# A change to a kernel

A Trainium2 kernel in raw Bass. Each change is traced through the code before it is run; then its result is given, and at the end why.

## The inputs

From the reference program:

~~~python
kernel_name = 'mk_gps_d1_gnn_r8_18a735'
~~~

The reference program's inputs, by name, type and shape:

~~~text
x: float32 [6250, 256]
src: int32 [100000]
dst: int32 [100000]
L0_gnn_W: float32 [256, 256]
L0_gnn_a_src: float32 [8, 32]
L0_gnn_a_dst: float32 [8, 32]
L0_gnn_gamma: float32 [256]
L0_gnn_beta: float32 [256]
L0_mix_w_qkv: float32 [768, 256, 5]
L0_mix_bn_gamma: float32 [768]
L0_mix_bn_beta: float32 [768]
L0_mix_w_dw: float32 [768, 1, 5]
L0_mix_w_pw: float32 [768, 32, 1]
L0_mix_w_res: float32 [256, 512, 1]
L0_mix_b_res: float32 [256]
L0_ffn_attention_mask: float32 [8, 1, 1, 512]
L0_ffn_wr: float32 [256, 1]
L0_ffn_br: float32 [1]
L0_ffn_w1: float32 [256, 1024]
L0_ffn_b1: float32 [1024]
L0_ffn_w2: float32 [1024, 256]
L0_ffn_b2: float32 [256]
~~~

## The kernel

This version passes the check below. Parts that the changes do not touch are left out, as marked.

~~~python
from contextlib import ExitStack
import numpy as np
import concourse.bass as bass
from concourse import mybir
F32 = mybir.dt.float32
I32 = mybir.dt.int32
BF16 = mybir.dt.bfloat16
ALU = mybir.AluOpType
ACT = mybir.ActivationFunctionType
P = 128
N = 6250
D = 256
KD = D // P
E = 100000
H = 8
HD = D // H
ROW = HD + 2
TAB = H * ROW
SUM = H * (HD + 1)
NT = -(-N // P)
BLK = 4
NB = -(-NT // BLK)
NTP = NB * BLK
NC = 16
# ... lines 25 to 27 left out
NTL = NC * NS
# ... lines 29 to 31 left out
RB = NS * P * NC
# ... lines 33 to 45 left out
    def __init__(self, sem, per, by=1, before=0):
        self.sem, self.per, self.by, self.before = sem, per, by, before
    def value(self, i, c):
        return (i * self.per + (self.before + c)) * self.by
    def wait(self, eng, i, c):
        eng.wait_ge(self.sem, self.value(i, c))
    def wait_before(self, eng, i, c):
        if not (isinstance(i, int) and i == 0):
            eng.wait_ge(self.sem, ((i - 1) * self.per + (self.before + c)) * self.by)
class Chain:
    def __init__(self, eng, sem):
        self.eng, self.sem, self.base, self.k = eng, sem, 0, 0
# ... lines 58 to 69 left out
    def do(self, ins):
        self.step(ins)
        self.done()
# ... lines 73 to 77 left out
def build(nc, A, out):
    with ExitStack() as ctx:
        def sb(name, shape, dt=F32):
            return ctx.enter_context(nc.sbuf_tensor(name, shape, dt))
        def sem(name):
            return ctx.enter_context(nc.semaphore(name))
# ... lines 84 to 91 left out
        sums_d = dram("sums_d", [RB + 2 * NC + 1, TAB])
        refs_d = dram("refs_d", [P, 2])
        pb = [ctx.enter_context(nc.psum_tensor(f"bank{i}", [P, 512], F32)) for i in range(8)]
# ... lines 95 to 100 left out
        nt_pack = sb("nt_pack", [1, NTL // 4], I32)
        tau_i = sb("tau_i", [1, NX], I32)
        nodecol = sb("nodecol", [P, NX])
        node_row = sb("node_row", [P, NT + 1], I32)
        end_row = sb("end_row", [P, 1], I32)
        end_ok = sb("end_ok", [P, 1])
        end_same = sb("end_same", [P, 2 * NC])
# ... lines 108 to 113 left out
        r1 = sb("r1", [P, (NT + 1) * TAB])
# ... lines 115 to 119 left out
            def take(self, *shape, dt=F32):
                n = int(np.prod(shape))
                v = self.region[:, self.at:self.at + n]
                self.at += n
                if dt != F32:
                    v = v.bitcast(dt)
                if len(shape) == 2:
                    v = v.rearrange("p (a b) -> p a b", b=shape[1])
                elif len(shape) == 3:
                    v = v.rearrange("p (a b c) -> p a b c", b=shape[1], c=shape[2])
                return v
# ... lines 131 to 133 left out
def prologue(nc, ctx, sem, L):
    A, pb, ident, ones, xn, sc = L["A"], L["pb"], L["ident"], L["ones"], L["xn"], L["sc"]
# ... lines 136 to 138 left out
    area = L["Area"](L["ring"])
# ... lines 140 to 161 left out
    area = L["Area"](L["rS"])
# ... lines 163 to 174 left out
    area = L["Area"](L["sde"])
# ... lines 176 to 215 left out
    with nc.Block() as block:
        @block.sync
        def _(sp):
            sp.dma_start(first_i, A["first"].to_broadcast([P, NTL])).then_inc(edge_in, 16)
# ... lines 220 to 223 left out
            for k in range(KD):
                sp.dma_start(W_sb[:, k, 0:SUM].rearrange("p (h r) -> p h r", r=HD + 1)[:, :, 1:HD + 1],
                             A["W"].rearrange("(k p) (h d) -> k p h d", p=P, d=HD)[k]).then_inc(w_in, 16)
            for j, name in enumerate(("a_src", "a_dst")):
                sp.dma_start(a_sb[:, j, :], A[name].to_broadcast([P, D])).then_inc(w_in, 16)
            sp.dma_start(end_i[0:E2, :], A["ends"]).then_inc(end_in, 16)
            sp.dma_start(endrow_i, A["end_nodes"][:, 1:E2 + 1].to_broadcast([P, E2])).then_inc(end_in, 16)
            sp.dma_start(endseq_i[0:H, :], A["end_nodes"].to_broadcast([H, E2 + 2])).then_inc(end_in, 16)
# ... lines 232 to 240 left out
            sp.dma_start(L["sums_d"][RB:ZROW + 1, :], A["zeros"]).then_inc(written, 16)
# ... lines 242 to 248 left out
            sp.wait_ge(written, 16 * (H + 4))
            sp.wait_ge(stored.sem, TURNS * 16)
        @block.gpsimd
        def _(g):
# ... lines 253 to 264 left out
            for t in range(NT + 1):
                g.indirect_dma_start(out=marks[:, t, :], out_offset=None, in_=L["marks_d"],
                                     in_offset=bass.IndirectOffsetOnAxis(ap=gidx[:, t:t + 1], axis=0)).then_inc(marks_in, 16)
# ... lines 268 to 271 left out
        def _(v):
# ... lines 273 to 299 left out
            v.sem_inc(index_set, 1)
# ... lines 301 to 317 left out
            ch.step(vec.tensor_scalar(L["end_same"][e, :], endrow[e, :], end[e, 0:1], None, ALU.is_equal))
# ... lines 319 to 348 left out
            four = nt_f[0:1, :].rearrange("p (k j) -> p k j", j=4)
# ... lines 350 to 354 left out
            ch.step(vec.tensor_copy(L["nt_pack"][0:1, :], pack_f[0:1, :]))
# ... lines 356 to 400 left out
            def body(i, more=True):
                if more:
                    normalise(i + 2)
                for u in range(U):
# ... lines 405 to 411 left out
                    nc.vector.tensor_copy(sd[:, bass.ds(t, 1), :],
                                          q[:, SUM:SUM + H].rearrange("p (o h) -> p o h", o=1)).then_inc(proj_out.sem, 1)
# ... lines 414 to 451 left out
            ch.do(vec.tensor_copy(L["node_row"][:, :], row))
            v.sem_inc(index_set, 1)
        @block.scalar
        def _(s):
            s.wait_ge(var_ready, 1)
            nc.scalar.activation(sc[:, 4, :], sc[:, 3, :], ACT.Sqrt).then_inc(std_ready, 1)
            def rows(i):
                for u in range(U):
# ... lines 460 to 462 left out
                    nc.scalar.activation(xr[:, u, :], xn[:, bass.ds(t, 1), :].rearrange("p o d -> p (o d)"),
                                         ACT.Copy).then_inc(xr_ready.sem, 1)
            def body(i, last=False):
                if not last:
                    rows(i + 1)
                for u in range(U):
                    xT_ready.wait(s, i, u + 1)
                    proj_ready.wait_before(s, i, u + 1)
                    nc.scalar.activation(xnT[:, u, :], T_bank[u][:, 0:D], ACT.Copy).then_inc(xT_out.sem, 1)
# ... lines 472 to 475 left out
        def _(pe):
# ... lines 477 to 514 left out
def row_moments(nc, ch, stats, sc, T=NTP):
# ... lines 516 to 524 left out
class Mix:
    def __init__(self, nc, sem, L):
        self.nc, self.L = nc, L
        self.pb, self.sc, self.xn = L["pb"], L["sc"], L["xn"]
        self.ident, self.ones = L["ident"][:, :], L["ones"][:, :]
        area = L["Area"](L["rS"])
# ... lines 531 to 539 left out
        area = L["Area"](L["r1"])
# ... lines 541 to 551 left out
        area = L["Area"](L["ring"][:, 3 * NC * TAB:4 * NC * TAB])
# ... lines 553 to 579 left out
        self.ksum, self.o1 = c("ksum", 4), c("o1", 4)
# ... lines 581 to 585 left out
    def loads(self, sp):
# ... lines 587 to 589 left out
        sp.dma_start(self.brow, A["b_res"].to_broadcast([P, D])).then_inc(self.w_in, 16)
# ... lines 591 to 599 left out
    def dve_start(self, ch, between):
        sc, v, pb = self.sc, self.nc.vector, self.pb
# ... lines 602 to 657 left out
        v.sem_inc(self.xn_free, 1)
# ... lines 659 to 682 left out
        v.sem_inc(self.bn_set, 1)
# ... lines 684 to 692 left out
    def pe_start(self, pe, between):
        mm, pb, ones = self.nc.tensor.matmul, self.pb, self.ones
# ... lines 695 to 706 left out
        def gram(i, us=range(BLK)):
            for u in us:
                self.hc_ready.wait(pe, i, u + 1)
                first = isinstance(i, int) and i == 0 and u == 0
                for k in range(KD):
                    ins = mm(pb[1 + k][:, k * P:D], self.hrow0[:, u, k * P:(k + 1) * P], self.hrow0[:, u, k * P:D],
# ... lines 713 to 722 left out
        for m in range(KD):
            for j in range(2):
                if m:
                    pe.wait_ge(self.prod_ready, j + 1)
                for k in range(KD):
                    ins = mm(pb[3 + j][:, 0:NQ // 2], self.cov[:, k, m * P:(m + 1) * P],
# ... lines 729 to 732 left out
        for c in range(QC):
            for k in range(KD):
                mm(pb[5][:, c:c + 1], self.prod[:, k, c * P:(c + 1) * P], ones[:, 0:1], start=k == 0, stop=k == KD - 1)
            for k in range(KD):
                ins = mm(pb[5][:, 8 + c:9 + c], self.wq[:, k, c * P:(c + 1) * P], self.mucol[:, k:k + 1], start=k == 0,
# ... lines 738 to 744 left out
    def by_row(self, ch, bank, out):
        v, d = self.nc.vector, self.scale_diag.rearrange("p (j n) -> p j n", n=P)
        ch.do(v.tensor_tensor(d, self.pb[bank][:, :].rearrange("p (j n) -> p j n", n=P),
                              self.ident.unsqueeze(1).to_broadcast([P, BLK, P]), ALU.mult))
        return v.reduce_sum(out, d, mybir.AxisListType.X)
    def more(self, i):
        return not isinstance(i, int) or i < NB - 1
    def pe_slot(self, pe, i, q, hook):
        hook(0)
        if q < 2:
            if self.more(i):
                self.pe_a(pe, i + 1, q, hook)
            else:
                if q == 0:
                    self.o1.wait(pe, i, 4)
                    self.spread_scale(pe, i)
# ... lines 761 to 767 left out
    def pe_a(self, pe, b, q, hook):
        mm, tr, pb = self.nc.tensor.matmul, self.nc.tensor.transpose, self.pb
# ... lines 770 to 782 left out
        for n in range(3 * q, 3 * q + 3):
            if n >= 2:
                self.mm_out.wait(pe, b, n - 1)
            c = self.order[n]
# ... lines 787 to 799 stand in the diff
        mm, pb = self.nc.tensor.matmul, self.pb
        if self.more(b):
# ... lines 802 to 804 left out
        def last_map(ms):
            self.o_ready.wait(pe, b, ms[-1] + 1)
            for j in range(BLK):
                for m in ms:
                    ins = mm(pb[1 + j // 2][:, (j % 2) * D:(j % 2 + 1) * D], self.ob[:, m, j * P:(j + 1) * P],
# ... lines 810 to 820 left out
    def pe_b(self, pe, b, hook):
        mm, pb = self.nc.tensor.matmul, self.pb
# ... lines 823 to 827 left out
        def key_sum(j, count):
            self.mm_out.wait(pe, b, count)
            if j >= 1:
                self.o1.wait(pe, b, j)
            mm(pb[0][:, :], self.blk, self.hp[:, 2 + j % 2, :], start=True, stop=True).then_inc(self.ksum.sem, 1)
        self.o_read.wait_before(pe, b, 1)
        key_sum(0, 2)
        for n in range(QC, 2 * QC):
# ... lines 836 to 839 left out
            mm(self.bank(n), self.pwbd[:, c, :], self.hp[:, c, :], start=True, stop=True).then_inc(self.mm_ready.sem, 1)
# ... lines 841 to 852 left out
    def spread_scale(self, pe, b):
        self.diag.wait(pe, b, 1)
        self.nc.tensor.matmul(self.pb[0][:, :], self.ones, self.scale_diag, start=True, stop=True).then_inc(self.spread.sem, 1)
    def act_slot(self, s, i, q, hook):
        hook(0)
        if q < 2:
            if self.more(i):
                self.act_a(s, i + 1, q, hook)
            else:
                if q == 0:
                    self.roots(s, i)
# ... lines 864 to 868 left out
            self.act_b(s, i + 1, hook)
        hook(3)
# ... lines 871 to 882 stand in the diff
            c = self.order[n]
            self.mm_ready.wait(s, b, n + 1)
# ... lines 885 to 894 left out
    def act_f(self, s, b, hook):
# ... lines 896 to 909 left out
        for j in range(BLK):
# ... lines 911 to 913 left out
            act(self.sq[:, 0, 0:D], self.fxb[:, j, :], ACT.Square,
                accum_out=self.sc[:, 9, bass.ds(4 * b + j, 1)]).then_inc(self.fx_sq.sem, 1)
        s.dma_start(self.L["fx_d"][bass.ds(4 * b, BLK), :, :].rearrange("t p d -> p t d"),
                    self.fxb).then_inc(self.fx_stored.sem, 16)
    def act_b(self, s, b, hook):
# ... lines 919 to 922 left out
        for n in range(QC, 2 * QC):
            k, c = n - QC, self.order[n - QC]
            if k == 4:
                for j in range(2):
                    act(self.vb[:, j, :], self.hp[:, 4 + j, :], ACT.Copy)
# ... lines 928 to 930 left out
            elif isinstance(b, int) and b == 0:
# ... lines 932 to 937 left out
            act(dst, self.bank(n), ACT.Copy if c >= 4 else ACT.Relu).then_inc(self.mm_out.sem, 1)
            if k in (1, 3):
                hook(1 + k // 2)
    def roots(self, s, b):
        self.sums_read.wait(s, b, 1)
        self.nc.scalar.activation(self.col[:, 0:2, :], self.col[:, 4:6, :], ACT.Sqrt).then_inc(self.root.sem, 1)
    def dve_slot(self, v, ch, i, q, hook):
# ... lines 945 to 951 left out
        elif self.more(i):
            self.dve_b(v, ch, i + 1, hook)
            if not isinstance(i, int) or i < NB - 2:
# ... lines 955 to 962 left out
    def dve_b(self, v, ch, b, hook):
        vec, pb = self.nc.vector, self.pb
# ... lines 965 to 967 left out
        v.sem_inc(self.s1_read.sem, 1)
        for j in range(4):
# ... lines 970 to 973 left out
            vec.tensor_tensor(self.ob[:, j, :], x, pb[0][:, :], ALU.mult).then_inc(self.o1.sem, 1)
            if j in (1, 2):
                hook(j)
    def dve_c(self, v, ch, b, q, hook):
        vec, pb = self.nc.vector, self.pb
        n1, n2, scale, t, r = (self.col[:, j, :] for j in (0, 1, 3, 6, 7))
        if q == 0:
# ... lines 981 to 983 left out
            ch.do(vec.reciprocal(n1, n1))
# ... lines 985 to 988 left out
            ch.do(vec.reciprocal(n2, n2))
            ch.do(vec.tensor_tensor(t, t, n2, ALU.mult))
            ch.do(vec.tensor_tensor(scale, scale, t, ALU.mult))
            vec.tensor_tensor(self.scale_diag.rearrange("p (j n) -> p j n", n=P),
                              self.ident.unsqueeze(1).to_broadcast([P, BLK, P]),
                              scale.unsqueeze(2).to_broadcast([P, BLK, P]), ALU.mult).then_inc(self.diag.sem, 1)
# ... lines 995 to 1000 left out
        ch.do(vec.tensor_tensor(val, val, pb[0][:, :].unsqueeze(1).to_broadcast([P, 2, 512]), ALU.mult))
# ... lines 1002 to 1005 left out
        for m in range(2):
            ch.do(vec.reciprocal(val[:, m, :], val[:, m, :]))
# ... lines 1008 to 1010 left out
    def dve_f(self, v, ch, b, hook):
        vec, pb = self.nc.vector, self.pb
# ... lines 1013 to 1021 left out
        ch.do(vec.reciprocal(n3, n3))
# ... lines 1023 to 1034 left out
def edges_and_mix(nc, ctx, sem, L):
    A, pb, ident, ones, sc = L["A"], L["pb"], L["ident"], L["ones"], L["sc"]
    iota_f, pcol, rank, nodecol, src_sb = (L[k] for k in ("iota_f", "pcol", "rank", "nodecol", "src_sb"))
# ... lines 1038 to 1044 stand in the diff
    pair = small.at
    dstb = small.take(NC * P // 2, dt=BF16)
    S = small.take(2 * 4, P).rearrange("p (u e) n -> p u e n", u=2)
    st = small.take(NC * P // 2, dt=BF16).rearrange("p (t e) -> p t e", e=P)
    mask = small.take(P + 1)
    score, pre, top, w, edge = (small.take(P) for _ in range(5))
# ... lines 1051 to 1053 left out
    ends_pre, ends_top, ends_w = (small.take(2 * NC) for _ in range(3))
    end_w8 = small.take(H)
    assert small.at <= 8600
# ... lines 1057 to 1063 stand in the diff
    row_in = [Count(sem(f"row_in{q}"), NC, 16) for q in range(4)]
    sums_stored = [Count(sem(f"sums_stored{q}"), 1, 16) for q in range(4)]
    dst_in, mask_in = Count(sem("dst_in"), 4, 16), Count(sem("mask_in"), 4, 16)
# ... lines 1067 to 1070 left out
    carry_in = [Count(sem(f"carry_in{k}"), 4, 16) for k in range(4)]
    S_built, msg_ready = Count(sem("S_built"), 16), Count(sem("msg_ready"), 16)
    summed, sum_out = Count(sem("summed"), 4 * NC), Count(sem("sum_out"), 4 * NC)
# ... lines 1074 to 1083 stand in the diff
        body(0)
        with eng.Fori(1, TA - 1) as i:
            body(i)
        body(TA - 1)
    def before_end(i, q, ahead):
        return not isinstance(i, int) or 4 * i + q + ahead < NS
    def values(x):
        return x.rearrange("p c (h r) -> p (c h) r", r=ROW)[:, :, 1:ROW]
    with nc.Block() as block:
        @block.sync
        def _(sp):
            def load_dst(g):
                sp.dma_start(dstb, L["rel_dst_d"].rearrange("(g c) e -> g (c e)", c=NC)[bass.ds(g, 1), :]
                             .to_broadcast([P, NC * P])).then_inc(dst_in.sem, 16)
            def load_mask(g):
                sp.dma_start(mask, L["mask_d"].rearrange("(g c) h e -> g (c h) e", c=NC)[bass.ds(g, 1), :, :]
                             .rearrange("o p e -> (o p) e")).then_inc(mask_in.sem, 16)
            def load_x(b):
                sp.dma_start(MIX.xin, L["xn_d"][bass.ds(BLK * b, BLK), :, :].rearrange("t p d -> p t d"))\
# ... lines 1103 to 1117 left out
            def body(i):
                for q in steps(i):
                    g, n = 4 * i + q, (q + 1) % 4
                    for k in range(4):
                        if before_end(i, q, 1):
                            sum_out.wait(sp, i, q * NC + max(4 * (k + 1), 5))
# ... lines 1124 to 1131 left out
                    if q == 0 and (not isinstance(i, int) or i < NB - 2):
# ... lines 1133 to 1139 left out
            sp.wait_ge(end_chain, REFS)
            sp.dma_start(L["refs_d"], refs).then_inc(end_chain, 16)
            sp.wait_ge(end_chain, REFS_STORED)
            sp.dma_start(ends[0:H, :].rearrange("h (c k) -> h c k", k=2),
# ... lines 1144 to 1149 stand in the diff
            def gather(g):
                q = g % 4
                if g >= 4:
                    sums_stored[q].wait(g_, g // 4 - 1, 1)
                    for k in range(4):
                        carry_in[k].wait(g_, 0, g - 3)
                for c in range(NC):
                    t = g * NC + c
                    g_.indirect_dma_start(out=rows[:, q, c, :], out_offset=None, in_=L["table_d"],
                                          in_offset=bass.IndirectOffsetOnAxis(ap=src_sb[:, t:t + 1], axis=0))\
# ... lines 1160 to 1162 left out
            g_.wait_ge(x_used, 3)
            def extra(n):
                t = g_.value_load(L["tau_i"][0:1, bass.ds(n, 1)], min_val=0, max_val=NTL - 1)
                if not (isinstance(n, int) and n == 0):
                    g_.wait_ge(x_added, n)
                nc.gpsimd.tensor_tensor(sde[:, bass.ds(t, 1), :], sde[:, bass.ds(t, 1), :], MIX.xsum[:, bass.ds(n, 1), :],
                                        ALU.add).then_inc(x_added, 1)
            extra(0)
            with g_.Fori(1, NX) as n:
                extra(n)
            gather(2)
            g_.wait_ge(x_added, NX)
            g_.wait_ge(MIX.bn_set, 1)
            for g in range(3, NS):
                gather(g)
            for g in range(NS - 4, NS):
                sums_stored[g % 4].wait(g_, g // 4, 1)
# ... lines 1180 to 1194 stand in the diff
            vec = nc.vector
            def extra_rows():
                for j in range(3):
                    v.wait_ge(x_dst_in[j], 16 * NC)
                    vec.tensor_tensor(st[:, :, :], x_dst[j].rearrange("p (t e) -> p t e", e=P),
                                      nodecol[:, j * NC:(j + 1) * NC].unsqueeze(2).to_broadcast([P, NC, P]),
# ... lines 1201 to 1206 left out
                    v.sem_inc(x_used, 1)
            def one_hot(i, q):
                dst_in.wait(v, i, q + 1)
                if not (isinstance(i, int) and i == 0 and q == 0):
# ... lines 1211 to 1213 left out
            def scores(i, q, at):
                row_in[at % 4].wait(v, i if q < 4 else i + 1, NC)
                parts_ready.wait(v, i, q + 1)
                e = edge.rearrange("p (t h) -> p t h", h=H)
                ch.do(vec.tensor_tensor(e, rows[:, at % 4, :, :].rearrange("p c (h r) -> p c h r", r=ROW)[:, :, :, 0],
# ... lines 1219 to 1221 left out
                ch.do(vec.tensor_tensor(e, e, sde[:, bass.ds((4 * i + q) * NC, NC), :], ALU.add))
                vec.scalar_tensor_tensor(edge, edge, 0.2, edge, ALU.mult, ALU.max).then_inc(edge_ready.sem, 1)
            def running_max(i, q):
# ... lines 1225 to 1227 left out
                if not (isinstance(i, int) and i == 0 and q == 0):
# ... lines 1229 to 1232 left out
                if not (isinstance(i, int) and i == 0 and q == 0):
                    wT_ready.wait(v, i, q)
                vec.tensor_tensor(w, score, top, ALU.subtract).then_inc(shifted.sem, 1)
            def one_hot_sum(i, k):
                u = k % 2
                if k >= 2:
                    summed.wait(v, i, 4 * (k - 1))
                else:
                    summed.wait_before(v, i, 4 * (4 * 4 + k - 1))
                vec.tensor_tensor(S[:, u, :, :], iota_f[:, :].unsqueeze(1).to_broadcast([P, 4, P]),
                                  rank[:, bass.ds(i * 4 * NC + 4 * k, 4)].unsqueeze(2).to_broadcast([P, 4, P]),
                                  ALU.is_equal).then_inc(S_built.sem, 1)
            def messages(i, q, k):
                if k == 0:
                    wT_ready.wait(v, i, q + 1)
                if not (isinstance(i, int) and i == 0 and q == 0):
                    carry_in[k].wait(v, i, q)
                m = values(rows[:, q % 4, 4 * k:4 * k + 4, :])
                vec.tensor_tensor(m, m, wT[:, 4 * k * H:4 * (k + 1) * H].unsqueeze(2).to_broadcast([P, 4 * H, HD + 1]),
# ... lines 1252 to 1261 left out
            one_hot_sum(0, 0)
# ... lines 1263 to 1265 left out
            def body(i, per):
                ch.turn(i, per)
# ... lines 1268 to 1275 stand in the diff
                        if k == 0 and before_end(i, q, 2):
                            one_hot(i, q + 2)
# ... lines 1278 to 1288 left out
            ch.do(vec.reduce_sum(refs[:, 0:1], hist, mybir.AxisListType.X))
            vec.tensor_copy(refs[:, 1:2], top[:, P - 1:P]).then_inc(end_chain, 1)
            for q in (2, 3):
                MIX.dve_slot(v, ch, TA - 1, q, lambda k: None)
            e8, m8 = slice(0, H), L["end_mask"]
            v.wait_ge(end_chain, ENDS_IN)
# ... lines 1295 to 1297 left out
            vec.tensor_tensor(ends_w[e8], ends[e8], ends_top[e8], ALU.subtract).then_inc(end_chain, 1)
            v.wait_ge(end_chain, TURNED)
            n = slice(0, 2 * NC)
            ch.step(vec.memset(end_sums, 0.0))
            ch.do(vec.tensor_scalar(end_w8[n], X[n, 0:H], L["end_ok"][n, 0:1], None, ALU.mult))
            v.wait_ge(end_rows_in, 16)
            m = end_rows.rearrange("p (h r) -> p h r", r=ROW)[:, :, 1:ROW]
            vec.tensor_tensor(m, m, end_w8[n].unsqueeze(2).to_broadcast([2 * NC, H, HD + 1]), ALU.mult)\
                .then_inc(end_chain, 1)
        @block.scalar
        def _(s):
            act = nc.scalar.activation
            def extra_dst():
                for n in range(NX):
                    t = s.value_load(L["tau_i"][0:1, n:n + 1], min_val=0, max_val=NTL - 1)
                    s.dma_start(x_dst[n // NC][:, (n % NC) * P:(n % NC + 1) * P],
                                A["windows"][bass.ds(t, 1), :].to_broadcast([P, P])).then_inc(x_dst_in[n // NC], 16)
            def copy_scores(i, q):
                scT_ready.wait(s, i, q + 1)
                act(score[:, 1:P], scT[:, 1:P], ACT.Copy).then_inc(score_out.sem, 1)
            def weigh(i, q):
                shifted.wait(s, i, q + 1)
                first = isinstance(i, int) and i == 0 and q == 0
                act(hist[:, bass.ds(4 * i + q, 1)], top[:, 1:2] if first else top[:, 0:1], ACT.Copy).then_inc(hist_out.sem, 1)
                act(w, w, ACT.Exp).then_inc(weighed.sem, 1)
            def evict(i, q, k):
                for e in range(4):
# ... lines 1325 to 1331 stand in the diff
            copy_scores(0, 0)
            weigh(0, 0)
            MIX.act_b(s, 0, lambda k: None)
            def store_sums(i, q):
                sum_out.wait(s, i, (q + 1) * NC)
                s.dma_start(sums_d[bass.ds((4 * i + q) * (P * NC), P * NC), :].rearrange("(r c) d -> r c d", c=NC),
# ... lines 1338 to 1349 left out
            all_turns(s, body)
            for q in (2, 3):
# ... lines 1352 to 1363 stand in the diff
            def extra_rows():
                for j in range(3):
# ... lines 1366 to 1368 left out
                    for e in range(NC):
                        ins = mm(X[:, e * 3 * H:(e + 1) * 3 * H], st[:, e, :], L["sd_nodes"][:, j * NC + e + 1, :],
                                 start=True, stop=True)
                    ins.then_inc(x_sde, 1)
                pe.wait_ge(x_used, 3)
# ... lines 1374 to 1381 stand in the diff
                            t4 = pe.snap(t4 // NT)
            def dst_scores(i, q):
                st_built.wait(pe, i, q + 1)
                if not (isinstance(i, int) and i == 0 and q == 0):
                    score_out.wait(pe, i, q)
                for e in range(NC):
                    ins = mm(X[:, e * 3 * H:(e + 1) * 3 * H], st[:, e, :], L["sd_nodes"][:, bass.ds(nts[e], 1), :],
# ... lines 1389 to 1393 left out
            def turn_weights(i, q):
                weighed.wait(pe, i, q + 1)
                if not (isinstance(i, int) and i == 0 and q == 0):
                    msg_ready.wait(pe, i, 4 * q)
                nc.tensor.transpose(wT, w, ident[:, :]).then_inc(wT_ready.sem, 1)
            def sums(i, q, k):
                S_built.wait(pe, i, 4 * q + k + 1)
# ... lines 1401 to 1411 stand in the diff
            MIX.pe_a(pe, 0, 0, lambda k: None)
            MIX.pe_a(pe, 0, 1, lambda k: None)
# ... lines 1414 to 1434 left out
            for q in (2, 3):
                MIX.pe_slot(pe, TA - 1, q, lambda k: None)
# ... lines 1437 to 1443 stand in the diff
    A, pb, ident, ones, sc = L["A"], L["pb"], L["ident"], L["ones"], L["sc"]
    acc = L["r1"][:, 0:T2 * TAB].rearrange("p (t d) -> p t d", d=TAB)
    area = L["Area"](L["sde"])
# ... lines 1447 to 1450 left out
    area = L["Area"](L["ring"])
    y = area.take(T2, D)
    w1 = area.take(KD, HF)
    w2 = area.take(HC, D)
    area = L["Area"](L["rS"])
    cmp = L["rS"][:, 0:15 * T2].rearrange("p (c t) -> p c t", c=15)
# ... lines 1457 to 1459 left out
    stats = area.take(BLK, 6)
    mom = area.take(5, BLK)
# ... lines 1462 to 1468 stand in the diff
    base, need = area.take(1), area.take(1)
    c = lambda name, per, by=1: Count(sem(name), per, by)
    w_in, row_in = sem("ffn_w_in"), sem("ffn_rows_in")
    dve3 = sem("dve3")
    tri_set = sem("tri_set")
# ... lines 1474 to 1480 left out
    h_mm, h_gelu = c("h_mm", HC), c("h_gelu", HC)
    y_mm, y_out, y_biased = c("y_mm", BLK), c("y_out", BLK), c("y_biased", 1)
# ... lines 1483 to 1488 stand in the diff
        return isinstance(i, int) and i == NFB - 1
    def tiles(i):
        return range(T2 - BLK * (NFB - 1)) if last(i) else range(BLK)
    def all_blocks(eng, body):
        body(0)
        with eng.Fori(1, NFB - 2) as i:
            body(i)
        body(NFB - 2)
        body(NFB - 1)
    with nc.Block() as block:
        @block.sync
        def _(sp):
            def loads(b):
                n = len(tiles(b))
                ts = bass.ds(BLK * b, n)
                xb_used.wait_before(sp, b, 1)
                sp.dma_start(xb[:, 0:n, :], L["xn_d"][ts, :, :].rearrange("t p d -> p t d")).then_inc(xn_in.sem, 16)
                xf_used.wait_before(sp, b, 1)
                sp.dma_start(xf[:, 0:n, :], A["x"].rearrange("(t p) d -> p t d", p=P)[:, ts, :]).then_inc(xf_in.sem, 16)
                sp.dma_start(fb[:, 0:n, :], L["fx_d"][ts, :, :].rearrange("t p d -> p t d")).then_inc(xf_in.sem, 16)
                if isinstance(b, int) and b == 0:
                    for dst, name, k in ((grow, "gamma", D), (brow, "beta", D), (wrow, "wr", D), (b2row, "b2", D), (br, "br", 1)):
                        sp.dma_start(dst, A[name].to_broadcast([P, k])).then_inc(row_in, 16)
# ... lines 1512 to 1515 left out
            def store(i):
                n = len(tiles(i))
                final.wait(sp, i, n)
                sp.dma_start(out.rearrange("(t p) d -> p t d", p=P)[:, bass.ds(BLK * i, n), :],
                             acc[:, bass.ds(BLK * i, n), 0:D]).then_inc(out_stored, 16)
            all_blocks(sp, store)
# ... lines 1522 to 1529 stand in the diff
            def bias(i):
                n = len(tiles(i))
                yt = y[:, bass.ds(BLK * i, n), :]
                y_out.wait(g, i, n)
                g.tensor_tensor(yt, yt, b2row.unsqueeze(1).to_broadcast([P, n, D]), ALU.add).then_inc(y_biased.sem, 1)
            bias(0)
            with g.Fori(1, NFB - 1) as i:
                bias(i)
            for k in range(9):
                g.wait_ge(counted, k + 1)
                g.partition_all_reduce(tot, cnt, P, bass.bass_isa.ReduceOp.add).then_inc(count_all, 1)
            bias(NFB - 1)
        @block.vector
        def _(v_):
            v = nc.vector
            ch = Chain(v_, dve3)
# ... lines 1546 to 1553 stand in the diff
            ch.do(v.tensor_tensor(f, f, n, ALU.mult))
            v_.wait_ge(row_in, 16 * 5)
            def moments(b, k):
                m = len(tiles(b))
                ch.step(v.memset(mom[:, 0, :], 0.0))
                for j in range(m):
                    ch.step(v.bn_stats(stats[:, j:j + 1, :], acc[:, bass.ds(BLK * b + j, 1), 0:D]))
# ... lines 1561 to 1563 left out
                std.wait(v_, b, k)
                ch.do(v.reciprocal(mom[:, 3, 0:m], mom[:, 4, 0:m]))
            def normalise(b, dst):
                ins = None
                for j in tiles(b):
                    ins = v.tensor_scalar(dst[:, j, :], acc[:, bass.ds(BLK * b + j, 1), 0:D].rearrange("p o d -> p (o d)"),
                                          mom[:, 2, j:j + 1], mom[:, 3, j:j + 1], ALU.subtract, ALU.mult)
                    if dst is wk:
                        ch.step(ins)
                return ins
            def block_rows(b, per):
                ch.turn(b, per)
# ... lines 1576 to 1584 stand in the diff
                normalise(b, wk)
                ch.done()
                ch.do(v.tensor_tensor(w, w, grow.unsqueeze(1).to_broadcast([P, m, D]), ALU.mult))
                ch.do(v.tensor_tensor(w, w, brow.unsqueeze(1).to_broadcast([P, m, D]), ALU.add))
                v.tensor_scalar(e, w, 0.0, None, ALU.min).then_inc(elu_min.sem, 1)
                elu_exp.wait(v_, b, 1)
                v.scalar_tensor_tensor(w, w, 0.0, e, ALU.max, ALU.add).then_inc(xb_used.sem, 1)
                xb_used.wait(v_, b, 1)
                xf_in.wait(v_, b, 2)
                ch.do(v.scalar_tensor_tensor(w, w, -1.0, xf[:, 0:m, :], ALU.add, ALU.add))
                for j in tiles(b):
                    t = bass.ds(BLK * b + j, 1)
                    ins = v.scalar_tensor_tensor(acc[:, t, 0:D].rearrange("p o d -> p (o d)"), fb[:, j, :],
# ... lines 1598 to 1602 left out
                xf_used.wait(v_, b, 1)
                moments(b, 2)
                xT2_ready.wait_before(v_, b, 2)
                normalise(b, xs).then_inc(xs_ready.sem, 1)
                xs_ready.wait(v_, b, 1)
                x = xs[:, 0:m, :]
                ch.do(v.tensor_tensor(w, x, wrow.unsqueeze(1).to_broadcast([P, m, D]), ALU.mult))
                ch.do(v.reduce_sum(wts[:, ts], w, mybir.AxisListType.X))
# ... lines 1611 to 1614 left out
            with v_.Fori(1, NFB - 1) as i:
                block_rows(i, per)
                assert ch.k == per, (ch.k, per)
            block_rows(NFB - 1, per)
# ... lines 1619 to 1628 left out
            ch.do(v.memset(key_hi[:, NT:T2], -1.0))
# ... lines 1630 to 1634 left out
            def count(k):
                ch.done()
                v_.sem_inc(counted, 1)
                v_.wait_ge(count_all, k + 1)
            def search(keys, half):
                ch.do(v.memset(base, 0.0))
                for r in range(4):
                    step = float(16 ** (3 - r))
                    ch.do(v.tensor_scalar(cand, digits, step, base, ALU.mult, ALU.add))
                    ch.do(v.tensor_tensor(cmp, keys.unsqueeze(1).to_broadcast([P, 15, T2]),
                                          cand.unsqueeze(2).to_broadcast([P, 15, T2]), ALU.is_ge))
                    ch.do(v.reduce_sum(cnt, cmp, mybir.AxisListType.X))
                    count(4 * half + r)
                    ch.do(v.tensor_scalar(cand, tot, float(KSEL), None, ALU.is_ge))
                    ch.do(v.reduce_sum(need, cand, mybir.AxisListType.X))
# ... lines 1650 to 1665 left out
            v_.sem_inc(ties_ready, 1)
            v_.wait_ge(ties, 1)
# ... lines 1668 to 1675 left out
            def last_sum(i):
                y_biased.wait(v_, i, 1)
# ... lines 1678 to 1684 left out
        def _(s):
# ... lines 1686 to 1689 left out
            def root(b, k):
                m = len(tiles(b))
                var.wait(s, b, k)
                act(mom[:, 4, 0:m], mom[:, 3, 0:m], ACT.Sqrt).then_inc(std.sem, 1)
            def exp(b):
                e = xb[:, 0:len(tiles(b)), :]
                elu_min.wait(s, b, 1)
                act(e, e, ACT.Exp).then_inc(elu_exp.sem, 1)
            def transposed(b):
                m = len(tiles(b)) * P
                for k in range(KD):
                    xT2_ready.wait(s, b, k + 1)
                    act(xT[:, k, 0:m], pb[k][:, 0:m], ACT.Copy).then_inc(xT2_out.sem, 1)
            def ffn(i):
                w = P * len(tiles(i))
# ... lines 1705 to 1713 left out
                for j in tiles(i):
                    y_mm.wait(s, i, j + 1)
                    act(y[:, bass.ds(BLK * i + j, 1), :].rearrange("p o d -> p (o d)"), pb[4 + j % 2][:, 0:D], ACT.Copy)\
# ... lines 1717 to 1728 left out
        def _(pe):
            mm = nc.tensor.matmul
            pe.wait_ge(w_in, 3 * 16)
            def transposes(b):
                xs_ready.wait(pe, b, 1)
                for k in range(KD):
                    for j in tiles(b):
                        ins = nc.tensor.transpose(pb[k][:, j * P:(j + 1) * P], xs[:, j, k * P:(k + 1) * P], ident[:, :])
                    ins.then_inc(xT2_ready.sem, 1)
            def ffn(i):
                w = P * len(tiles(i))
                for m in range(HC):
# ... lines 1741 to 1745 left out
                    for k in range(KD):
                        ins = mm(h_bank[m % 4][:, 0:w], w1[:, k, m * P:(m + 1) * P], xT[:, k, 0:w], start=k == 0, stop=k == 1)
                    ins.then_inc(h_mm.sem, 1)
                h_gelu.wait(pe, i, HC)
                for j in tiles(i):
# ... lines 1751 to 1756 left out
                    for m in range(HC):
                        ins = mm(pb[4 + j % 2][:, 0:D], h1[:, m, j * P:(j + 1) * P], w2[:, m, :], start=m == 0,
                                 stop=m == HC - 1)
# ... lines 1760 to 1766 stand in the diff
def kernel(x, src, dst, L0_gnn_W, L0_gnn_a_src, L0_gnn_a_dst, L0_gnn_gamma, L0_gnn_beta, L0_mix_w_qkv,
           L0_mix_bn_gamma, L0_mix_bn_beta, L0_mix_w_dw, L0_mix_w_pw, L0_mix_w_res, L0_mix_b_res,
           L0_ffn_attention_mask, L0_ffn_wr, L0_ffn_br, L0_ffn_w1, L0_ffn_b1, L0_ffn_w2, L0_ffn_b2):
    import concourse.bacc as bacc
    from concourse.bass_utils import run_bass_kernel_spmd
# ... lines 1772 to 1794 left out
    ends[:, 2:] = np.repeat(firsts, 2, axis=0)
    stream_firsts = np.repeat(np.concatenate([firsts[:, :1], firsts], axis=1), H, axis=0)
# ... lines 1797 to 1799 left out
    arrays = {
# ... lines 1801 to 1825 left out
        "zeros": np.zeros((2 * NC + 1, TAB), np.float32),
# ... lines 1827 to 1831 left out
    out = nc.dram_tensor("out", [T2 * P, D], F32, kind="ExternalOutput").ap()
# ... lines 1833 to 1835 left out
~~~

## The check

Each version is built for the chip and then run in the instruction-level simulator with its race detector on. The run must end, and the outputs must be finite and agree with the reference within bounds. A version can fail by a data race, a semaphore race, a deadlock, NaN or inf, wrong values, a read of memory that it has not written, or a refusal by the build. The simulator fills memory that was never written with NaN and refuses most reads of bytes that still belong to an earlier tile.

## Change 1, to the kernel above

~~~diff
--- before.py
+++ after.py
@@ -787,13 +787,13 @@
             for k in range(KD):
                 ins = mm(self.bank(n), self.wq[:, k, c * P:(c + 1) * P], self.hT[:, k, :], start=k == 0, stop=k == 1)
             ins.then_inc(self.mm_ready.sem, 1)
-            if n == 0 and not (isinstance(b, int) and b == 0):
-                self.o1.wait_before(pe, b, 4)
-                self.spread_scale(pe, b - 1)
             if n:
                 square_a(n - 1)
             if n < 3 * q + 2:
                 hook(1 + n - 3 * q)
+            if n == 0 and not (isinstance(b, int) and b == 0):
+                self.o1.wait_before(pe, b, 4)
+                self.spread_scale(pe, b - 1)
         if q:
             square_a(5)
     def pe_f(self, pe, b, hook):
@@ -871,12 +871,12 @@
     def act_a(self, s, b, q, hook):
         act = self.nc.scalar.activation
         if q == 0:
-            if not (isinstance(b, int) and b == 0):
-                self.roots(s, b - 1)
             self.mm_ready.wait_before(s, b, 6)
             for k in range(KD):
                 self.hT_ready.wait(s, b, k + 1)
                 act(self.hT[:, k, :], self.bank(k), ACT.Copy).then_inc(self.hT_out.sem, 1)
+            if not (isinstance(b, int) and b == 0):
+                self.roots(s, b - 1)
             self.mm_ready.wait_before(s, b, 12)
             self.o1.wait_before(s, b, 4)
         for n in range(3 * q, 3 * q + 3):
@@ -1038,7 +1038,6 @@
     sums_d = L["sums_d"]
     sde = L["sde"][:, :].rearrange("p (t h) -> p t h", h=H)
     rows = L["ring"][:, :].rearrange("p (q c d) -> p q c d", q=4, c=NC)
-    acc = L["r1"][:, :].rearrange("p (t d) -> p t d", d=TAB)
     MIX = Mix(nc, sem, L)
     small = L["Area"](L["rS"])
     small.at = MIX.end
@@ -1057,7 +1056,9 @@
     x_dst = [L["rS"][:, pair:pair + NC * P].bitcast(I32)] + \
         [L["ring"][:, 2 * NC * TAB + j * NC * P:2 * NC * TAB + (j + 1) * NC * P].bitcast(I32) for j in range(2)]
     end_rows, end_sums = rows[0:2 * NC, 2, 0, :], rows[0:2 * NC, 3, 0, :]
-    X, Y, Z = pb[4], pb[5], (pb[6], pb[7])
+    X, Y = pb[4], pb[5]
+    Z = (pb[6][:, 0:SUM], pb[7][:, 0:SUM], Y[:, P:P + SUM])
+    z_of = [(q + c) % 3 for q in range(4) for c in range(NC)]
     parts = X[:, 0:3 * NC * H].rearrange("p (t k h) -> p t k h", k=3, h=H)
     scT = X[:, 384:512]
     wT = Y[:, 0:P]
@@ -1074,10 +1075,8 @@
     x_dst_in = [sem(f"x_dst_in{j}") for j in range(3)]
     x_built, x_sde, x_used, x_added = sem("x_built"), sem("x_sde"), sem("x_used"), sem("x_added")
     dve2 = sem("dve2")
-    mixed = sem("mixed")
     end_chain, end_rows_in = sem("end_chain"), sem("end_rows_in")
     REFS, REFS_STORED, ENDS_IN, SHIFTED, WEIGHED, TURNED, MESSAGES, SUMMED, OUT, STORED = 1, 17, 33, 34, 35, 36, 37, 38, 39, 55
-    acc_zero, acc_in = sem("acc_zero"), sem("acc_in")
     def steps(i):
         return range(4) if not isinstance(i, int) or i < TA - 1 else range(NS - 4 * (TA - 1))
     def all_turns(eng, body):
@@ -1144,6 +1143,7 @@
                          L["refs_d"].rearrange("(c h) k -> h c k", h=H)).then_inc(end_chain, 16)
             sp.wait_ge(end_chain, OUT)
             sp.dma_start(sums_d[RB:RB + 2 * NC, :], end_sums).then_inc(end_chain, 16)
+            sp.wait_ge(end_chain, STORED)
         @block.gpsimd
         def _(g_):
             MIX.pool_start()
@@ -1180,15 +1180,6 @@
             g_.indirect_dma_start(out=end_rows, out_offset=None, in_=sums_d,
                                   in_offset=bass.IndirectOffsetOnAxis(ap=L["end_row"][0:2 * NC, 0:1], axis=0))\
                 .then_inc(end_rows_in, 16)
-            g_.wait_ge(mixed, 1)
-            nc.gpsimd.memset(acc[:, NT, :], 0.0).then_inc(acc_zero, 1)
-            g_.wait_ge(end_chain, STORED)
-            for t in range(NT):
-                g_.indirect_dma_start(out=acc[:, t, :], out_offset=None, in_=sums_d,
-                                      in_offset=bass.IndirectOffsetOnAxis(ap=L["node_row"][:, t:t + 1], axis=0))\
-                    .then_inc(acc_in, 16)
-            g_.wait_ge(acc_in, 16 * NT)
-            g_.wait_ge(acc_zero, 1)
         @block.vector
         def _(v):
             ch = Chain(v, dve2)
@@ -1268,8 +1259,8 @@
                 for q in steps(i):
                     def hook(k):
                         if k < 3 or before_end(i, q, 1):
+                            one_hot_sum(i, 4 * q + k + 1)
                             messages(i, q + (k + 1) // 4, (k + 1) % 4)
-                            one_hot_sum(i, 4 * q + k + 1)
                         if k == 0 and before_end(i, q, 1):
                             scores(i, q + 1, q + 1)
                             ch.do(vec.tensor_copy(score[:, 0:1], top[:, P - 1:P]))
@@ -1325,7 +1316,7 @@
                     c = 4 * k + e
                     summed.wait(s, i, q * NC + c + 1)
                     act(rows[:, q, c, :].rearrange("p (h r) -> p h r", r=ROW)[:, :, 1:ROW],
-                        Z[c % 2][:, 0:SUM].rearrange("p (h r) -> p h r", h=H), ACT.Copy).then_inc(sum_out.sem, 1)
+                        Z[z_of[q * NC + c]].rearrange("p (h r) -> p h r", h=H), ACT.Copy).then_inc(sum_out.sem, 1)
             MIX.act_start(s, extra_dst)
             for q in range(2):
                 MIX.act_a(s, 0, q, lambda k: None)
@@ -1352,12 +1343,11 @@
                 MIX.act_slot(s, TA - 1, q, lambda k: None)
             s.wait_ge(MIX.fx_stored.sem, 16 * NB)
             s.wait_ge(MIX.fx_sq.sem, 4 * NB)
-            s.sem_inc(mixed, 1)
             s.wait_ge(end_chain, SHIFTED)
             act(ends_w[0:H], ends_w[0:H], ACT.Exp).then_inc(end_chain, 1)
             s.wait_ge(end_chain, SUMMED)
             act(end_sums.rearrange("p (h r) -> p h r", r=ROW)[:, :, 1:ROW],
-                Z[0][0:2 * NC, 0:SUM].rearrange("p (h r) -> p h r", h=H), ACT.Copy).then_inc(end_chain, 1)
+                Z[0][0:2 * NC, :].rearrange("p (h r) -> p h r", h=H), ACT.Copy).then_inc(end_chain, 1)
         @block.tensor
         def _(pe):
             mm = nc.tensor.matmul
@@ -1374,8 +1364,10 @@
             nts = []
             def node_tiles(i, q):
                 nts.clear()
-                for k in range(4):
-                    t4 = pe.value_load(L["nt_pack"][0:1, bass.ds((4 * i + q) * 4 + k, 1)], min_val=0, max_val=NT ** 4 - 1)
+                _, quads = nc.values_load_multi_w_load_instructions(
+                    L["nt_pack"][0:1, bass.ds((4 * i + q) * 4, 4)], [mybir.EngineType.PE], min_val=0, max_val=NT ** 4 - 1,
+                    skip_runtime_bounds_check_because="each packed number is built from four window tiles in 0..NT-1")
+                for t4 in quads:
                     for e in range(4):
                         nts.append(pe.snap(t4 % NT))
                         if e < 3:
@@ -1401,11 +1393,12 @@
                 msg_ready.wait(pe, i, 4 * q + k + 1)
                 for e in range(4):
                     c = 4 * k + e
-                    if c >= 2 or q:
-                        sum_out.wait(pe, i, q * NC + c - 1)
+                    n = q * NC + c
+                    if z_of[n] in z_of[:n]:
+                        sum_out.wait(pe, i, n - z_of[:n][::-1].index(z_of[n]))
                     else:
-                        sum_out.wait_before(pe, i, 4 * NC + c - 1)
-                    mm(Z[c % 2][:, 0:SUM], S[:, k % 2, e, :],
+                        sum_out.wait_before(pe, i, 4 * NC - z_of[::-1].index(z_of[n]))
+                    mm(Z[z_of[n]], S[:, k % 2, e, :],
                        rows[:, q, c, :].rearrange("p (h r) -> p h r", r=ROW)[:, :, 1:ROW], start=True, stop=True)\
                         .then_inc(summed.sem, 1)
             MIX.pe_start(pe, extra_rows)
@@ -1437,7 +1430,7 @@
             pe.wait_ge(end_chain, WEIGHED)
             nc.tensor.transpose(X[0:2 * NC, 0:H], ends_w[0:H], ident[0:H, 0:H]).then_inc(end_chain, 1)
             pe.wait_ge(end_chain, MESSAGES)
-            mm(Z[0][0:2 * NC, 0:SUM], L["end_same"][0:2 * NC, :],
+            mm(Z[0][0:2 * NC, :], L["end_same"][0:2 * NC, :],
                end_rows.rearrange("p (h r) -> p h r", r=ROW)[:, :, 1:ROW], start=True, stop=True).then_inc(end_chain, 1)
 T2 = NT + 1
 def combine_and_ffn(nc, ctx, sem, L, out):
@@ -1462,7 +1455,7 @@
     grow, brow, wrow, b2row = (area.take(D) for _ in range(4))
     b1 = area.take(HC)
     br = area.take(1)
-    rec = area.take(T2, H)
+    rec = area.take(BLK, H)
     wts, key_hi, key_lo, sel, wsel, t0, t1 = (area.take(T2) for _ in range(7))
     ki, km = area.take(T2, dt=I32), area.take(T2, dt=I32)
     cand, cnt, tot = area.take(15), area.take(15), area.take(15)
@@ -1483,6 +1476,7 @@
     counted, count_all = sem("counted"), sem("count_all")
     ties_ready, ties = sem("ties_ready"), sem("ties")
     final, out_stored = c("final", BLK), sem("out_stored")
+    acc_in = c("acc_in", BLK, 16)
     h_bank = (pb[2], pb[3], pb[6], pb[7])
     NFB = (T2 + BLK - 1) // BLK
     def last(i):
@@ -1522,8 +1516,15 @@
             sp.wait_ge(out_stored, 16 * NFB)
         @block.gpsimd
         def _(g):
+            g.memset(acc[:, NT, :], 0.0).then_inc(tri_set, 1)
+            for t in range(NT):
+                if t and t % BLK == 0:
+                    g.wait_ge(acc_in.sem, 16 * t)
+                g.indirect_dma_start(out=acc[:, t, :], out_offset=None, in_=L["sums_d"],
+                                     in_offset=bass.IndirectOffsetOnAxis(ap=L["node_row"][:, t:t + 1], axis=0))\
+                    .then_inc(acc_in.sem, 16)
             g.memset(tri, 1.0).then_inc(tri_set, 1)
-            g.wait_ge(tri_set, 1)
+            g.wait_ge(tri_set, 2)
             g.affine_select(out=tri, in_=tri, compare_op=ALU.is_gt, fill=0.0, base=0, pattern=[[1, P]],
                             channel_multiplier=-1).then_inc(tri_set, 1)
             g.wait_ge(row_in, 16 * 5)
@@ -1546,8 +1547,6 @@
             n, f = sc[:, 5, :], sc[:, 6, :]
             v.wait_ge(fx_root, 1)
             v.tensor_scalar(n, n, MINN, None, ALU.max).then_inc(fx_n, 1)
-            ch.do(v.tensor_scalar(rec, acc[:, :, ROW - 1::ROW], 1e-30, None, ALU.max))
-            ch.do(v.reciprocal(rec, rec))
             v.wait_ge(fx_tanh, 1)
             ch.do(v.tensor_scalar(f, f, MAXN, None, ALU.min))
             ch.do(v.reciprocal(n, n))
@@ -1576,9 +1575,16 @@
                 m = len(tiles(b))
                 ts = bass.ds(BLK * b, m)
                 a, w, e = acc[:, ts, 0:D], wk[:, 0:m, :], xb[:, 0:m, :]
+                if isinstance(b, int) and b == NFB - 1:
+                    v_.wait_ge(acc_in.sem, 16 * NT)
+                    v_.wait_ge(tri_set, 1)
+                else:
+                    acc_in.wait(v_, b, BLK)
+                ch.do(v.tensor_scalar(rec[:, 0:m, :], acc[:, ts, ROW - 1::ROW], 1e-30, None, ALU.max))
+                ch.do(v.reciprocal(rec[:, 0:m, :], rec[:, 0:m, :]))
                 ch.do(v.tensor_tensor(w.rearrange("p t (h d) -> p t h d", d=HD),
                                       acc[:, ts, :].rearrange("p t (h r) -> p t h r", r=ROW)[:, :, :, 1:HD + 1],
-                                      rec[:, ts, :].unsqueeze(3).to_broadcast([P, m, H, HD]), ALU.mult))
+                                      rec[:, 0:m, :].unsqueeze(3).to_broadcast([P, m, H, HD]), ALU.mult))
                 xn_in.wait(v_, b, 1)
                 ch.do(v.tensor_tensor(a, w, e, ALU.add))
                 moments(b, 1)
@@ -1760,7 +1766,7 @@
                     ins.then_inc(y_mm.sem, 1)
             transposes(0)
             all_blocks(pe, ffn)
-            pe.wait_ge(tri_set, 2)
+            pe.wait_ge(tri_set, 3)
             pe.wait_ge(ties_ready, 1)
             mm(pb[6][:, 0:T2], tri, t0, start=True, stop=True)
             mm(pb[7][:, 0:T2], ones[:, :], t0, start=True, stop=True).then_inc(ties, 1)
~~~

### Trace

1. Hunks in order.
- pe_a: `spread_scale` moves after `hook(1)` at n=0. It touches bank 0 and the diag and spread semaphores.
- act_a: `roots` moves after the two hT copies.
- The `acc` view is dropped from edges_and_mix.
- Z becomes three views, the third being `Y[:, P:P + SUM]` in pb[5]; `z_of` is new.
- `mixed`, `acc_zero` and the old `acc_in` are removed, and SP gains a wait on STORED.
- The Pool block loses the acc memset and gathers.
- The DVE hook builds S before the messages.
- evict, sums and the end matmul use the new Z; four packed numbers are loaded in one call.
- In combine, `rec` shrinks to [BLK, H], a Count `acc_in` is new, the gathers move here, tri_set gains one increment and rec is computed per block.

2. Does the moved `spread_scale` close a cycle? PE at n=0 issues the matmul with its mm_ready increment, then `hook(1)`, then waits diag. The hook body on PE is left out; if it is sums(i, q, 1), it needs msg_ready 4q+2, which DVE gives in its own hook(0). It also needs evictions. For q=0, c=7 the previous user of that view is c=4, so ACT must have reached its own hook(1). ACT gets there after hT, roots, o1 of b-1 and mm_ready 1. mm_ready 1 precedes the PE hook, and roots needs sums_read of b-1. None of these needs spread. The printed lines show no cycle.

3. Does the moved `roots` starve PE? PE needs hT_out for its n=0 matmul, and that now comes earlier. diag needs roots, which ACT issues with no new wait on PE beyond hT_ready, and the hT transposes come before spread in both versions. This closes as far as the lines are printed.

4. Shapes of Z. HD=32, so SUM=8*33=264. Y[:, 128:392] lies inside 512 fp32, one bank. Each output is 264 columns, below 512. `Z[0][0:2 * NC, :]` is the former slice. These are legal.

5. Waits of the rotation. z_of for q=0 is 0,1,2,0,...; at q=1, c=0 it is 1, and n=15 had 0, so z equals n % 3 throughout. At n=3 the reversed prefix [2,1,0] has 0 at index 2, so PE waits sum_out 1, the eviction of n=0. At n=20 (z=2) the last earlier use is n=17; the wait is 20-2=18 evictions, which covers it. Across a turn, z_of[63]=0, so n=0 waits for 64 of the previous turn. n=1 waits for 64-2=62, covering n=61 with z=1. n=2 waits for 64-1=63, covering n=62 with z=2. The bytes of each view are protected between PE and ACT.

6. Who else uses bank 5? `wT = Y[:, 0:P]` is written by `transpose(wT, w, ...)` on PE and read by DVE in messages: `vec.tensor_tensor(m, m, wT[:, 4 * k * H:...])`. In the old code bank 5 held only wT in this loop. The transpose waited `msg_ready.wait(pe, i, 4 * q)` and messages waited wT_ready, so PE and DVE alternated on the bank. Now PE also writes Z[2] there and ACT reads it.

7. Is a Z[2] matmul ordered with the messages reads? Take i=0, q=0. DVE issues messages(0,0,0), so msg_ready=1. PE sums(0,0,0) waits S_built 1 and msg_ready 1, then issues c=0, c=1 and c=2. c=2 goes to Z[2] in bank 5 with only a wait_before, which is void in the first turn. DVE meanwhile runs hook(0): `one_hot_sum(i, 1)`, which for k=1 in the first turn also waits for nothing, then messages(0,0,1). That reads wT columns 32 to 63 of the same bank. Its printed waits are wT_ready only for k == 0, and carry_in only when q or i is non-zero; neither refers to summed. Nothing orders c=2's write with this read.

8. Does a later block close it? For block k'=4q+2, one_hot_sum waits `summed` 4*(k'-1), so block k'-2 is finished. Block k'-1's matmuls may still run while DVE reads wT for k'. At q=0, k'=2, block 1 has c=5 with z=2, and its mm waits msg_ready 2 and sum_out 3, not msg_ready 3. The overlap is allowed again. Putting one_hot_sum before messages shifts the timing and adds the k'-2 order only.

9. Does ACT add another pair? `act(rows..., Z[z_of[...]]...)` for c=2 waits summed 3 and reads bank 5. DVE messages for block 1 reads bank 5 with no wait on sum_out. This is a second unordered pair, read against read.

10. Are disjoint columns enough? The Trainium skill's PSUM page says any two of TensorE, ScalarE and VectorE on one bank and quadrant at once raise PSUM_COLLISION, disjoint columns and two reads included, with no stall. All four quadrants are used by wT, Z[2] and the eviction. The kept code respects this elsewhere: dst_scores writes X[:, 0:384] only after `score_out.wait(pe, i, q)`, where ACT read scT at X[:, 384:512], disjoint columns. For Y no such wait exists.

11. Do `start=True` writes to Z[2] damage wT? Only bits are cleared, not data, and wT is no accumulation. Values stay right if no collision occurs.

12. End block. SP waits STORED=55, so the end rows of sums_d have landed before the Block ends, and Pool waits all four sums_stored. The gathers in the next Block therefore read stored data. `mixed` had one waiter, which is removed too. `acc_zero` and the old `acc_in` go with theirs.

13. acc_in in combine. T2=50, NFB=13, NT=49. Pool issues t=0..3 and waits 64 before t=4, so block 0's wait for 64 is met only by its own four gathers. b=11 waits 48*16=768. b=12 waits 784 and tri_set 1, where tile 49 is the memset. tri_set 1 comes from the first memset on the in-order Pool queue, the affine_select waits 2 and PE waits 3. These close.

14. `rec[:, 0:m, :]` is written before use in each block, and ch.do orders each step. The per-block count stays equal for every block, so `ch.k == per` holds. `cmp` covers rS columns 0 to 749; the takes in front of rec are partly left out, so that overlap is not judged.

15. The combined load uses a builder helper whose result shape is not printed; four values are taken, as in the old loop. No fault shows there.

16. Weighing. Semaphore counts, gathers and shapes hold. The fault is the sharing of bank 5: PE writes Z[2] and ACT reads it while DVE reads wT, unordered from the first step onward. A PSUM bank conflict is the forecast and is met in the first turn. The remaining doubt is whether the detector counts disjoint columns of one bank as a conflict.

Verdict before the run: it fails with a data race (chance of passing: 30 in 100).

### Result

The version failed with a data race.

~~~text
PsumBankConflict: PSUM bank conflict (core 0): PE WRITE(bank5) and the earlier DVE READ(bank5) both use PSUM bank 5, partitions 0-31, and nothing orders them: the earlier instruction is DVE instruction #538 and engine PE is only synchronized with DVE instructions through #534.
Prior Instruction I-4689 : DVE TensorTensor out=[dt.float32@ring_set+1089:[[17408, 128], [34, 32], [1, 33]]] in=[dt.float32@ring_set+1089:[[17408, 128], [34, 32], [1, 33]], dt.float32@bank5_set+32:[[512, 128], [1, 32], [0, 33]]] op=AluOpType.mult  update:S[msg_ready]++1
Current Instruction I-8221 :  PE Matmult out=[dt.float32@bank5_set+128:[[512, 128], [1, 264]]] in=[dt.float32@ring_set+545:[[17408, 128], [34, 8], [1, 33]], dt.float32@rS_set+5073:[[8600, 128], [1, 128]]] start_tensor_calc=True stop_tensor_calc=True tile_size=(128, 128) tile_position=(0, 0)  update:S[summed]++1
~~~

## Trying a fix

Step 7 found it: I-8221, PE's `c=2` write at `bank5_set+128`, meets I-4689, DVE's `k=1` read at `bank5_set+32`; DVE #538 lies past #534. `Z` must leave bank 5, which also removes step 9's ACT pair. No other bank is visibly free, so two views remain.

~~~diff
--- before.py
+++ after.py
@@ -1058,6 +1058,6 @@
     end_rows, end_sums = rows[0:2 * NC, 2, 0, :], rows[0:2 * NC, 3, 0, :]
     X, Y = pb[4], pb[5]
-    Z = (pb[6][:, 0:SUM], pb[7][:, 0:SUM], Y[:, P:P + SUM])
-    z_of = [(q + c) % 3 for q in range(4) for c in range(NC)]
+    Z = (pb[6][:, 0:SUM], pb[7][:, 0:SUM])
+    z_of = [c % 2 for q in range(4) for c in range(NC)]
     parts = X[:, 0:3 * NC * H].rearrange("p (t k h) -> p t k h", k=3, h=H)
     scT = X[:, 384:512]
~~~

Bank 5 again holds only wT in this loop. With period two, the kept formula waits for n-1 evictions inside a turn, and for 63 and 64 of the previous turn at n=0 and n=1, as the passing kernel did. The remaining risk is a second fault that the early stop hid: the moved `roots` and `spread_scale` against left-out hooks, or the shrunken `rec` shifting later takes under `cmp`. Printed lines show neither, so passing is likely. Chance of passing: 82 in 100.

The patched version passed the check.

The run confirms that moving `Z` out of bank 5 cures the fault; the patched version was not run on a chip. "`Z` must leave bank 5" is too strong: waits ordering PE, ACT and DVE each against the others there would also serve. The third view is given up. "Bank 5 again holds only wT" rests on the left-out `self.bank`. The moved `roots`, `spread_scale` and gathers passed together; no run tested them alone.

## Why change 1 failed

The Trainium skill's PSUM page decides the case: two engines in one bank and quadrant must be ordered, even at disjoint columns. Before the change, `msg_ready.wait(pe, i, 4 * q)` and `wT_ready` ordered PE's transpose against DVE's reads, and the sums went to other banks. By that page, when two such accesses overlap in time a chip raises PSUM_COLLISION, the run ends with status 1004, and the read mostly gets wrong data.

The trace in hindsight. The forecast was right. Steps 7 and 10 decided it. The message settles the doubt in step 16: columns 32 to 63 and 128 to 391 do not overlap, yet the pair is reported. Step 9's second pair, ACT's eviction of `Z[2]` against the `wT` read, is not in the message and is absent from the patched version. Steps 2 and 3 rested on left-out PE, ACT and DVE lines, and so did step 6 in saying that bank 5 held only `wT` in the loop, since `self.bank` is not printed. Step 3 is wrong that `hT_ready` is the only wait on PE newly in front of `roots`: `self.mm_ready.wait_before(s, b, 6)` now stands there too. It holds nothing back, because ACT already waited for that count in `act_a` of block b-1. Step 14 is wrong that the count is equal for every block: the last block has two tiles, so its `moments` and `normalise` step `ch` fewer times. The assertion stands only in the loop body, whose blocks have four tiles each, and each of them gains the same two `ch.do` calls. The moved `spread_scale` and `roots`, and the gathers moved to the next Block, stay in the patched version.

To carry over. When an engine's access is added in the spare columns of a PSUM bank, list every other engine's access to that bank in the same 32-partition quadrants and find the wait that orders each pair, since disjoint columns do not separate them.
